# A change to a kernel

A Trainium2 kernel in raw Bass. Each change is traced through the code before it is run; then its result is given, and at the end why.

## The inputs

From the reference program:

~~~python
kernel_name = 'mk_macaron_d1_jaxref_r4_90f700'
~~~

The reference program's inputs, by name, type and shape:

~~~text
L0_attn_hidden: float32 [4, 1024, 256]
L0_attn_norm1_w: float32 [256]
L0_attn_norm2_w: float32 [256]
L0_attn_g_wq: float32 [256, 256]
L0_attn_g_kv_down: float32 [256, 64]
L0_attn_g_k_up: float32 [64, 64]
L0_attn_g_v_up: float32 [64, 64]
L0_attn_g_wo: float32 [256, 256]
L0_attn_l_wq: float32 [256, 256]
L0_attn_l_wk: float32 [256, 64]
L0_attn_l_wv: float32 [256, 64]
L0_attn_l_wo: float32 [256, 256]
L0_ffn_sim_matrix: float32 [256, 8]
L0_ffn_gates: float32 [8]
L0_ffn_q_proj: float32 [8, 256, 128]
L0_ffn_k_proj: float32 [8, 256, 128]
L0_ffn_v_proj: float32 [8, 256, 128]
L0_ffn_o_proj: float32 [8, 128, 256]
~~~

## The kernel

This version passes the check below. Parts that the changes do not touch are left out, as marked.

~~~python
import concourse.bass as bass
from concourse import mybir
from contextlib import ExitStack
P = 128
B, S, C = 4, 1024, 256
TILES = S // P
CT = C // P
HALF = 512
E, D = 8, 128
H, KVH, HD = 16, 4, 16
LAT = 64
WIN = 64
QK = (H + KVH) * HD
QKV = QK + KVH * HD
GW = LAT + H * HD
LW = QKV
AW = GW + LW + 2 * C
SPAN = P + WIN
XM = 4
PR = 6
STORE = 2
LAG = 2
MASKED = -30000.0
K_ID, K_NEG, K_WIN, K_TRI8, K_COS = 0, 128, 256, 256 + SPAN, 256 + SPAN + 64
K_TRI = K_COS + 4 * 64
K_ALL = K_TRI + 128
F32, F16, F32R, I32 = mybir.dt.float32, mybir.dt.float16, mybir.dt.float32r, mybir.dt.int32
ALU, ACT, AX = mybir.AluOpType, mybir.ActivationFunctionType, mybir.AxisListType
class Mem:
    def __init__(self, nc, ctx):
        def sb(name, shape, dt=F32):
            return ctx.enter_context(nc.sbuf_tensor(name, shape, dt))
        self.const = sb("const", [P, K_ALL])
# ... lines 34 to 39 left out
        self.o_hi = sb("o_hi", [P, E * C], F32R)
        self.o_lo = sb("o_lo", [P, E * C], F32R)
# ... lines 42 to 46 left out
        self.sig = sb("sig", [P, E])
        self.norm_w = sb("norm_w", [P, 2, CT])
        self.xa = sb("xa", [P, TILES, C])
        self.xb = sb("xb", [P, TILES, C])
        self.xn = sb("xn", [P, TILES, C])
# ... lines 52 to 54 left out
        self.stats = sb("stats", [P, TILES, 6])
        self.mv = sb("mv", [P, TILES, 2])
# ... lines 57 to 62 left out
        self.ps = ctx.enter_context(nc.psum_tensor("ps", [P, 8, HALF], F32))
    def at(self, name, word, n, dt=F32):
        words = n // 2 if dt == F16 else n
        assert (word + words) * 4 <= self.arena_bytes, (name, word + words)
        self.views += 1
        return self.nc.alloc_sbuf_tensor_at(f"{name}_{self.views}", [P, n], dt, offset=self.base + 4 * word, align_bytes=4)[:]
    def carve(self, *parts):
        word, views = 0, {}
        for name, n, dt in parts:
            views[name] = self.at(name, word, n, dt)
            word += n // 2 if dt == F16 else n
        return views
class Chain:
    def __init__(self, eng, sem):
        self.eng, self.sem, self.n = eng, sem, 0
    def done(self, ins):
        self.n += 1
        ins.then_inc(self.sem, 1)
    def wait(self):
        self.eng.wait_ge(self.sem, self.n)
    def link(self, ins):
        self.done(ins)
        self.wait()
def semaphores(nc, ctx, stage, names):
    return {name: ctx.enter_context(nc.semaphore(f"{stage}_{name}")) for name in names.split()}
def rsqrt(nc, chain, out, t, x):
    chain.link(nc.vector.tensor_scalar(t.bitcast(I32), x.bitcast(I32), 1, None, ALU.logical_shift_right))
    chain.link(nc.vector.tensor_scalar(out.bitcast(I32), t.bitcast(I32), -1.0, float(0x5F3759DF), ALU.mult, ALU.add))
    for _ in range(3):
        chain.link(nc.vector.scalar_tensor_tensor(t, out, -0.5, out, ALU.mult, ALU.mult))
        chain.link(nc.vector.tensor_tensor(t, t, x, ALU.mult))
        last = nc.vector.scalar_tensor_tensor(out, t, 1.5, out, ALU.add, ALU.mult)
        chain.link(last)
SETUP_SEMS = "x const w0 w1 w2 oo aw misc cast stage hi chain pchain pre sq exp"
def setup(nc, m, q, stored, ins):
    v = m.carve(("wst", 3 * E * CT * D, F32), ("ost", E * C, F32), ("ast", CT * AW, F32),
                ("sim", CT * E, F32), ("sq", CT * E, F32), ("ones", P, F32), ("gt", E, F32), ("rn", E, F32), ("rt", E, F32))
    wst = v["wst"].rearrange("p (w k d) -> p w k d", w=3, d=D)
    ast = v["ast"].rearrange("p (t n) -> p t n", t=CT)
    sim = v["sim"].rearrange("p (t e) -> p t e", t=CT)
    sq = v["sq"].rearrange("p (t e) -> p t e", t=CT)
    ones, gt, rn, rt = v["ones"], v["gt"], v["rn"], v["rt"]
    norm_ps = m.ps[:, 0, 0:E]
    with nc.Block() as block:
# ... lines 107 to 112 stand in the diff
            sp.dma_start(m.norm_w[:, 1, :], ins["L0_attn_norm2_w"].rearrange("(t p) -> p t", p=P),
                         allow_slow_non_contiguous=True).then_inc(q["misc"], 16)
            sp.dma_start(gt, ins["L0_ffn_gates"].partition_broadcast(P)).then_inc(q["misc"], 16)
            for i, n in enumerate(("q", "k", "v")):
# ... lines 117 to 123 stand in the diff
        def _(pool):
            chain = Chain(pool, q["pchain"])
            chain.done(nc.gpsimd.memset(m.zeros16[:], 0.0))
            nc.gpsimd.memset(ones, 1.0).then_inc(q["pre"], 1)
            pool.wait_ge(q["hi"], 4)
            nc.gpsimd.tensor_tensor(m.o_lo[:], v["ost"], m.o_hi[:].bitcast(F32), ALU.subtract)
# ... lines 130 to 137 left out
        def _(act):
            at = 0
            for name, n in (("L0_attn_g_kv_down", LAT), ("L0_attn_g_wq", C), ("L0_attn_l_wq", C), ("L0_attn_l_wk", KVH * HD),
                            ("L0_attn_l_wv", KVH * HD), ("L0_attn_g_wo", C), ("L0_attn_l_wo", C)):
                act.dma_start(ast[:, :, at:at + n], ins[name].rearrange("(t p) n -> p t n", p=P)).then_inc(q["aw"], 16)
                at += n
            act.dma_start(m.kv_up[:, 0:KVH * HD], ins["L0_attn_g_k_up"]).then_inc(q["aw"], 16)
            act.dma_start(m.kv_up[:, KVH * HD:], ins["L0_attn_g_v_up"]).then_inc(q["aw"], 16)
# ... lines 146 to 155 left out
        def _(dve):
            chain = Chain(dve, q["chain"])
            dve.wait_ge(q["misc"], 64)
            nc.vector.tensor_tensor(sq, sim, sim, ALU.mult).then_inc(q["sq"], 1)
            dve.wait_ge(q["const"], 16)
            nc.vector.tensor_copy(m.ident16[:], m.const[:, K_ID:K_ID + P])
            for j in range(2):
                nc.vector.tensor_scalar(m.win16[:, j, :], m.const[:, K_WIN:K_WIN + SPAN], -MASKED, MASKED, ALU.mult, ALU.add)
            nc.vector.tensor_scalar(m.tri16[:], m.const[:, K_TRI:K_TRI + P], -MASKED, MASKED, ALU.mult, ALU.add)
            dve.wait_ge(q["exp"], 1)
            chain.link(nc.vector.tensor_scalar(gt, gt, 1.0, None, ALU.add))
            chain.link(nc.vector.reciprocal(m.sig[:], gt))
            dve.wait_ge(q["stage"], 1)
            chain.link(nc.vector.tensor_scalar(gt, norm_ps, 1e-24, None, ALU.max))
            rsqrt(nc, chain, rn, rt, gt)
# ... lines 171 to 176 stand in the diff
            dve.wait_ge(q["aw"], 16 * 9)
            for t in range(CT):
                for i, (a, n) in enumerate(((0, GW), (GW, LW))):
                    nc.vector.tensor_scalar(ast[:, t, a:a + n], ast[:, t, a:a + n], m.norm_w[:, i, t:t + 1], None,
                                            ALU.mult).then_inc(q["cast"], 1)
            dve.wait_ge(q["hi"], 3)
            nc.vector.tensor_tensor(m.w_lo[:, 2], wst[:, 2], m.w_hi[:, 2].bitcast(F32), ALU.subtract)
            dve.wait_ge(q["hi"], 5)
            nc.vector.tensor_tensor(m.a_lo[:], ast, m.a_hi[:].bitcast(F32), ALU.subtract)
def clear(nc, q):
    ids = [s.num for s in q.values()]
    assert max(ids) - min(ids) == len(ids) - 1
# ... lines 189 to 203 stand in the diff
        done(nc.vector.tensor_scalar(out[:, t, :], x[:, t, :], m.mv[:, t, 0:1], rstd[:, t:t + 1],
                                     ALU.subtract, ALU.mult))
def normed_mean_square(nc, m, chain, out):
    rstd = m.small[:, 1, :]
    chain.link(nc.vector.tensor_tensor(out, m.mv[:, :, 1], rstd, ALU.mult))
    chain.link(nc.vector.tensor_tensor(out, out, rstd, ALU.mult))
def transpose_rows(nc, m, pe, src, h, ct, bank):
    for t in range(4):
        ins = nc.tensor.transpose(m.ps[:, bank, t * P:t * P + P], src[:, 4 * h + t, ct * P:ct * P + P],
                                  m.const[:, K_ID:K_ID + P])
    return ins
def three_pass(nc, out, w_hi, w_lo, x_hi, x_lo, first, last):
    nc.tensor.matmul(out, w_hi, x_hi, start=first, stop=False)
    nc.tensor.matmul(out, w_lo, x_hi, start=False, stop=False)
    return nc.tensor.matmul(out, w_hi, x_lo, start=False, stop=last)
def load_rows(sp, m, sem, x_dram, b):
    for h in range(2):
        sp.dma_start(m.xa[:, 4 * h:4 * h + 4, :],
                     x_dram[bass.ds(b, 1), h * HALF:(h + 1) * HALF, :].rearrange("b (t p) c -> p (b t) c", p=P)).then_inc(sem, 16)
def ffn(nc, m, q, stored, b, x_dram, out_dram, first):
    x, out = (m.xa, m.xb) if first else (m.xb, m.xb)
    v = m.carve(("xmh", XM * CT * HALF, F32R), ("xml", XM * CT * HALF, F32R), ("qt", S, F32), ("kt", S, F32),
                ("vt", HALF, F32), ("v", TILES * D, F32), ("p", 2 * S, F32), ("at_hi", S, F32R), ("at_lo", S, F32R),
                ("m16", TILES * E, F16), ("lg", TILES * E, F32), ("gated", TILES * E, F32), ("mask", TILES * E, F32),
# ... lines 228 to 234 stand in the diff
    vv = v["v"].rearrange("p (t d) -> p t d", t=TILES)
    pp = v["p"].rearrange("p (r n) -> p r n", r=2)
    te = lambda n: v[n].rearrange("p (t e) -> p t e", t=TILES)
    m16, lg, gated, mask, w, w2 = (te(n) for n in ("m16", "lg", "gated", "mask", "w", "w2"))
    qt, kt, vt, at_hi, at_lo, cnt, rsum, nmax, rinv = (v[n] for n in
        ("qt", "kt", "vt", "at_hi", "at_lo", "cnt", "rsum", "nmax", "rinv"))
    lg_t = v["p"][0:E, 0:S]
# ... lines 242 to 248 stand in the diff
    EARLY = 0
    AB = [7, 4]
    score_bank = lambda i: [7, 1][i % 2] if i < 4 else [4, 6][i % 2]
    probs_bank = lambda n: 0 if n < 4 else n % 2
    OB = [1, 0] * (2 * EARLY) + [2, 3] * (8 - 2 * EARLY) + [2, 3, 5, 6] * 4
# ... lines 254 to 256 left out
    before = [sum(len(chunks(j)) for j in range(i)) for i in range(TILES + 1)]
# ... lines 258 to 264 left out
            if name[0] in work:
                work[name[0]](int(name[1]))
    def add_scaled(engine, eng, chain, j):
        part = scaled[:, j % 2]
        eng.wait_ge(q["y"], 4 * j + 4)
# ... lines 270 to 283 stand in the diff
        @block.vector
        def _(dve):
            chain = Chain(dve, q["chain"])
            layernorm(nc, m, chain, x, m.xn, lambda ins: ins.then_inc(q["xln"], 1))
            normed_mean_square(nc, m, chain, ss)
            chain.link(nc.vector.tensor_scalar(ss, ss, float(C), 1e-24, ALU.mult, ALU.max))
            rsqrt(nc, chain, rn, m.small[:, 4, :], ss)
            for n in range(4):
                h, ct = divmod(n, 2)
                r = slice(h * HALF, (h + 1) * HALF)
# ... lines 294 to 331 stand in the diff
                dve.wait_ge(q["mb"], n + 1)
                if n >= XM:
                    dve.wait_ge(q["qkv"], n - XM + 1)
                mb = ps[:, MB[n % 2], :].unsqueeze(1).to_broadcast([P, CT, HALF])
                for o, i in ((xmh, m.xt_hi), (xml, m.xt_lo)):
                    nc.vector.tensor_tensor(o[:, n % XM], i[:, :, r].bitcast(F32), mb, ALU.mult).then_inc(q["xm"], 1)
            def row_max(i):
# ... lines 339 to 341 left out
                chain.link(nc.vector.tensor_tensor(dg, dg, m.const[:, K_NEG:K_NEG + P], ALU.add))
                nc.vector.tensor_reduce(nmax[:, i:i + 1], sc[:, 0:(i + 1) * P], AX.X, ALU.max, negate=True).then_inc(q["nm"], 1)
# ... lines 344 to 349 left out
            def attended_low(h):
                dve.wait_ge(q["ath"], h + 1)
                r = slice(h * HALF, (h + 1) * HALF)
                nc.vector.tensor_tensor(at_lo[:, r], ps[:, AB[h], :], at_hi[:, r].bitcast(F32), ALU.subtract).then_inc(q["atl"], 1)
            def add_outputs(j):
                dve.wait_ge(q["exp"], j + 1)
                if first and j == 0:
                    dve.wait_ge(stored, 16 * TILES // STORE)
                chain.link(nc.vector.reciprocal(rinv[:, j:j + 1], rsum[:, j:j + 1]))
                nc.vector.tensor_scalar(w2[:, j, :], w[:, j, :], rinv[:, j:j + 1], None, ALU.mult).then_inc(q["w2"], 1)
                dve.wait_ge(q["w2"], j + 1)
                for n, e in enumerate((0, 1, 4, 5)):
                    z = 4 * j + e // 2
                    if n % 2 == 0:
                        dve.wait_ge(q["zz"], z + 1)
                    src = x if e == 0 else out
# ... lines 366 to 383 stand in the diff
            for j in range(TILES - 1):
                add_scaled(nc.gpsimd, pool, chain, j)
        @block.scalar
        def _(act):
            for n in range(4):
                h, ct = divmod(n, 2)
                act.wait_ge(q["tr"], n + 1)
                nc.scalar.copy(m.xt_hi[:, ct, h * HALF:(h + 1) * HALF], ps[:, XB[n], :]).then_inc(q["hi"], 1)
# ... lines 392 to 398 stand in the diff
                act.wait_ge(q["qkv"], E * (h + 1))
                if h:
                    act.wait_ge(q["vt"], 1)
                nc.scalar.activation(qt[:, r], ps[:, QB[0], :], ACT.Copy, scale=float(D) ** -0.5).then_inc(q["ev"], 1)
                nc.scalar.copy(kt[:, r], ps[:, QB[1], :]).then_inc(q["ev"], 1)
# ... lines 404 to 407 left out
            def exponentials(i):
# ... lines 409 to 411 left out
                nc.scalar.activation(pp[:, i % 2, 0:(i + 1) * P], scores_of(i)[:, 0:(i + 1) * P], ACT.Exp, bias=nmax[:, i:i + 1],
                                     accum_out=rsum[:, i:i + 1]).then_inc(q["exp"], 1)
            def attended_high(h):
                act.wait_ge(q["pv"], h + 1)
                nc.scalar.copy(at_hi[:, h * HALF:(h + 1) * HALF], ps[:, AB[h], :]).then_inc(q["ath"], 1)
            def scale_outputs(j):
                act.wait_ge(q["w2"], j + 1)
                if j >= 2:
                    act.wait_ge(q["res"], j - 1)
                for e in (2, 3, 6, 7):
                    z = 4 * j + e // 2
                    if e % 2 == 0:
                        act.wait_ge(q["zz"], z + 1)
                    nc.scalar.activation(scaled[:, j % 2, e // 4 * 2 + e % 2, :], ps[:, OB[z], (e % 2) * C:(e % 2 + 1) * C], ACT.Copy,
                                         scale=w2[:, j, e:e + 1]).then_inc(q["y"], 1)
# ... lines 427 to 433 left out
        def _(pe):
# ... lines 435 to 437 left out
                transpose_rows(nc, m, pe, m.xn, h, ct, XB[n]).then_inc(q["tr"], 1)
            for h in range(2):
                pe.wait_ge(q["lo"], 2 * h + 2)
                for ct in range(CT):
                    r = slice(h * HALF, (h + 1) * HALF)
# ... lines 443 to 455 stand in the diff
                    last = nc.tensor.matmul(ps[:, MB[n % 2], t * P:(t + 1) * P], m16[:, 4 * h + t, e:e + 1].to_broadcast([P, P]),
                                            m.ident16[:], start=True, stop=True)
                last.then_inc(q["mb"], 1)
            def project(n):
# ... lines 460 to 463 left out
                for i in range(3):
                    for ct in range(CT):
                        last = three_pass(nc, ps[:, QB[i], :], m.w_hi[:, i, e * CT + ct], m.w_lo[:, i, e * CT + ct],
                                          xmh[:, n % XM, ct], xml[:, n % XM, ct], e == 0 and ct == 0, e == E - 1 and ct == CT - 1)
                last.then_inc(q["qkv"], 1)
            def values(h):
                pe.wait_ge(q["ev"], 3 * h + 3)
                for t in range(4):
                    last = nc.tensor.transpose(ps[:, VB[h], t * P:(t + 1) * P], vt[:, t * P:(t + 1) * P], m.const[:, K_ID:K_ID + P])
                last.then_inc(q["vt"], 1)
            def scores(i):
# ... lines 475 to 480 left out
                for a in range(0, n, HALF):
                    z = min(n, a + HALF)
                    last = nc.tensor.matmul(ps[:, score_bank(i) + a // HALF, 0:z - a], qt[:, i * P:(i + 1) * P], kt[:, a:z],
                                            start=True, stop=True)
                last.then_inc(q["s"], 1)
            def turn_probs(j):
# ... lines 487 to 492 left out
                for c, (k0, k1) in enumerate(chunks(j)):
# ... lines 494 to 496 left out
                    for k in range(k0, k1):
                        last = nc.tensor.transpose(ps[:, probs_bank(n), (k - k0) * P:(k - k0 + 1) * P],
                                                   pp[:, j % 2, k * P:(k + 1) * P], m.const[:, K_ID:K_ID + P])
                    last.then_inc(q["ptc"], 1)
            def attend(h):
# ... lines 502 to 505 left out
                for k in range(keys):
                    q0 = max(0, k - 4 * h) * P
                    last = nc.tensor.matmul(ps[:, AB[h], q0:HALF], vv[:, k, :], pt[h][:, k, q0:HALF], start=k == 0, stop=k == keys - 1)
                last.then_inc(q["pv"], 1)
            def outputs(j):
# ... lines 511 to 513 left out
                for ep in range(4):
                    z = 4 * j + ep
                    if OB[z] in OB[:z]:
                        last_use = z - 1 - OB[:z][::-1].index(OB[z])
                        pe.wait_ge(q["z" if last_use % 2 == 0 else "y"], 2 * (last_use // 2 + 1))
# ... lines 519 to 525 stand in the diff
                    mask_rows(n + 1)
                project(n)
                if n >= E:
                    run(work, early[n - E])
            run(work, late)
ATT_SEMS = ("chain pchain u ss rs tr hi lo lat latc pj qkv sqd rsq rsp qn khi hl va xb qkt qkc s e "
            "at att an tr2 hi2 lo2 o r used")
def attention(nc, m, q, local):
# ... lines 534 to 538 left out
    U = m.xa
# ... lines 540 to 549 left out
    pr = [v[name][:, i * 2 * HALF:(i + 1) * 2 * HALF].rearrange("p (j n) -> p j n", j=2) for name, i in place]
# ... lines 551 to 553 left out
    lat_t = m.at("lat", qt_word, S)[0:LAT, :]
    row_junk = m.at("junk", qt_word, TILES * C).rearrange("p (t c) -> p t c", t=TILES)
    at = [m.at_xt_lo[:, i, HALF:] for i in range(2)]
    ms, ss, rs, guess8 = (m.small[:, i, :] for i in (6, 2, 3, 4))
    rc = m.rc[:].rearrange("p (t h) -> p t h", t=4)
    ps, ps16 = m.ps, m.ps[:].bitcast(F16)
    cos = m.const[:, K_COS + 128 * local:K_COS + 128 * local + 64].rearrange("p (t f) -> p t f", t=TILES)
    sin = m.const[:, K_COS + 128 * local + 64:K_COS + 128 * local + 128].rearrange("p (t f) -> p t f", t=TILES)
    def rotary(h):
        r, shape = slice(HP * h, HP * h + HP), [P, HP, HS, HD // 2]
        pair = qkv[:, r, 0:QK].rearrange("p t (h f z) -> p t h f z", h=HS, z=2)
        to = rot[:, r, :].rearrange("p t (h f z) -> p t h f z", h=HS, z=2)
        cb, sb_ = (x[:, r, :].unsqueeze(2).to_broadcast(shape) for x in (cos, sin))
        return pair[:, :, :, :, 0], pair[:, :, :, :, 1], to, cb, sb_
    wo = GW + LW + (C if local else 0)
    XB, JB, LB = [0, 1, 6, 7], [2, 3], [4, 5]
    QKB = [6, 4, 5, 7, 0, 1] + 6 * [7]
# ... lines 571 to 577 left out
    SB, VB, AB = [0, 2], [4, 5], 6
    OB = [7, 7, 0, 1]
    steps, unit_end = [], []
    per = 1 if local else 2
    for h in range(2):
        for g in range(KVH):
            for k in range(4 * h + 4):
                a0, a1 = max(k * P, h * HALF), (h + 1) * HALF
                if local:
# ... lines 587 to 594 left out
    for i, n in enumerate(range(0, len(steps) + LAG * per, per)):
# ... lines 596 to 600 left out
        if n >= LAG * per:
            done = n - LAG * per + per
            plan.append(("p", done - per))
# ... lines 604 to 606 left out
            pending = [u for u, end in enumerate(unit_end) if end == done]
# ... lines 608 to 615 left out
    with nc.Block() as block:
        @block.gpsimd
        def _(pool):
            chain = Chain(pool, q["pchain"])
            chain.link(nc.gpsimd.memset(va, 0.0))
            chain.link(nc.gpsimd.memset(va[:, :, :, HD:HD + 1], 1.0))
            for h in range(2):
                r = slice(HP * h, HP * h + HP)
                pool.wait_ge(q["qkv"], HP * h + HP)
                even, odd, to, cb, sb_ = rotary(h)
                p1, p2 = (m.xn[:, i, :].rearrange("p t c -> p (t c)")[:, 0:HP * QK // 2].rearrange("p (t h f) -> p t h f", t=HP, h=HS)
                          for i in (slice(0, 4), slice(4, 8)))
                if h:
                    pool.wait_ge(q["rsp"], h)
                chain.done(nc.gpsimd.tensor_tensor(p1, even, sb_, ALU.mult))
                chain.link(nc.gpsimd.tensor_tensor(p2, odd, cb, ALU.mult))
                nc.gpsimd.tensor_tensor(to[:, :, :, :, 1], p1, p2, ALU.add).then_inc(q["rsp"], 1)
                nc.gpsimd.tensor_copy(va[:, r, :, 0:HD], qkv[:, r, QK:].rearrange("p t (g d) -> p t g d", d=HD)).then_inc(q["va"], 1)
            if local:
                for h in range(2):
                    r = slice(HP * h, HP * h + HP)
                    nc.gpsimd.tensor_tensor(m.xb[:, r, :], m.xb[:, r, :], U[:, r, :], ALU.add).then_inc(q["xb"], 1)
# ... lines 638 to 658 stand in the diff
                dve.wait_ge(q["qkv"], HP * h + HP)
                if h:
                    dve.wait_ge(q["rsq"], h)
                chain.done(nc.vector.tensor_tensor(t1, even, cb, ALU.mult))
                chain.link(nc.vector.tensor_tensor(t2, odd, sb_, ALU.mult))
                nc.vector.tensor_tensor(to[:, :, :, :, 0], t1, t2, ALU.subtract).then_inc(q["rsq"], 1)
            sums, guess, norms = (v[n_] for n_ in ("sums", "guess", "norms"))
            def head_sums(h):
                dve.wait_ge(q["sqd"], h + 1)
                chain.link(nc.vector.tensor_reduce(sums, squares[h].rearrange("p (n d) -> p n d", d=HD), AX.X, ALU.add))
            def head_norms(h):
                chain.link(nc.vector.tensor_scalar(sums, sums, 1.0 / HD, 1e-6, ALU.mult, ALU.add))
                rsqrt(nc, chain, norms, guess, sums)
# ... lines 672 to 674 left out
                for o, h0, hn in ((kn, H, KVH), (qn, 0, H)):
                    nc.vector.tensor_tensor(o.rearrange("p (t h) d -> p t h d", t=HP),
                                            rot[:, HP * h:HP * h + HP, h0 * HD:(h0 + hn) * HD].rearrange("p t (h d) -> p t h d", d=HD),
                                            nv[:, :, h0:h0 + hn].unsqueeze(3).to_broadcast([P, HP, hn, HD]), ALU.mult).then_inc(q["qn"], 1)
            def two_parts(h):
                dve.wait_ge(q["qn"], 2 * (h + 1))
                if h:
                    dve.wait_ge(q["qkt"], 6)
                    for z in range(2):
                        chain.done(nc.vector.tensor_copy(ke[:, :, z, 0:2, :], kn.unsqueeze(2).to_broadcast([P, HP * KVH, 2, HD])))
                else:
                    dve.wait_ge(q["khi"], 2)
                chain.link(nc.vector.tensor_copy(qe[:, :, 0::2, :], qn.unsqueeze(2).to_broadcast([P, HP * H, 2, HD])))
                for z in range(2):
                    nc.vector.tensor_tensor(ke[:, :, z, 2:4, :], kn.unsqueeze(2).to_broadcast([P, HP * KVH, 2, HD]),
                                            ke[:, :, z, 0:2, :], ALU.subtract).then_inc(q["hl"], 1)
                nc.vector.tensor_tensor(qe[:, :, 1::2, :], qn.unsqueeze(2).to_broadcast([P, HP * H, 2, HD]), qe[:, :, 0::2, :],
                                        ALU.subtract).then_inc(q["hl"], 1)
# ... lines 693 to 705 left out
            def unit_out(u):
# ... lines 707 to 709 left out
                nc.vector.tensor_copy(at[u % 2], ps[:, VB[u % 2], :]).then_inc(q["at"], 1)
            def unit_norm(u):
# ... lines 712 to 715 left out
                nc.vector.tensor_tensor(m.xn[:, 4 * h:4 * h + 4, g * 64:(g + 1) * 64].rearrange("p t (h d) -> p t h d", d=HD),
                                        a[:, :, :, 0:HD], rc.unsqueeze(3).to_broadcast([P, 4, 4, HD]), ALU.mult).then_inc(q["an"], 1)
            def take_rows(n):
                dve.wait_ge(q["tr2"], n + 1)
                r = slice(0, HALF)
                nc.vector.tensor_copy(m.xt_hi[:, n, r], ps[:, OB[0], :]).then_inc(q["hi2"], 1)
                dve.wait_ge(q["hi2"], n + 1)
                nc.vector.tensor_tensor(m.xt_lo[:, n, r], ps[:, OB[0], :], m.xt_hi[:, n, r].bitcast(F32), ALU.subtract).then_inc(q["lo2"], 1)
            def add_outputs(j):
                dve.wait_ge(q["o"], j + 1)
                both = slice(2 * j, 2 * j + 2)
                if local:
                    dve.wait_ge(q["xb"], j // 2 + 1)
# ... lines 729 to 734 stand in the diff
                nc.vector.tensor_tensor(m.xt_lo[:, ct, HALF:], ps[:, VB[ct], :], m.xt_hi[:, ct, HALF:].bitcast(F32),
                                        ALU.subtract).then_inc(q["lo2"], 1)
            for j in (2, 3):
                add_outputs(j)
        @block.scalar
        def _(act):
            def take_row_half(n):
                h, ct = divmod(n, 2)
# ... lines 743 to 754 stand in the diff
            act.wait_ge(q["rs"], 1)
            for h in range(2):
                if not local:
                    act.wait_ge(q["lat"], h + 1)
                    nc.scalar.copy(lat_t[:, h * HALF:(h + 1) * HALF], ps[0:LAT, LB[h], :]).then_inc(q["latc"], 1)
                for t in range(HP * h, HP * h + HP):
                    act.wait_ge(q["pj"], t + 1)
                    nc.scalar.activation(qkv[:, t, :], ps[:, JB[t % 2], 0:QKV], ACT.Copy, scale=rs[:, t:t + 1]).then_inc(q["qkv"], 1)
                act.wait_ge(q["qkv"], HP * h + HP)
                nc.scalar.activation(squares[h].rearrange("p (t n) -> p t n", t=HP), qkv[:, HP * h:HP * h + HP, 0:QK],
                                     ACT.Square).then_inc(q["sqd"], 1)
            act.wait_ge(q["qn"], 1)
            for z in range(2):
                nc.scalar.copy(ke[:, :, z, 0:2, :], kn.unsqueeze(2).to_broadcast([P, HP * KVH, 2, HD])).then_inc(q["khi"], 1)
# ... lines 769 to 774 left out
            def exponentials(n0):
                for n in range(n0, min(n0 + per, len(steps))):
# ... lines 777 to 780 left out
                    w_ = 2 * w if local else w
# ... lines 782 to 784 left out
            for ct in range(2):
                act.wait_ge(q["tr2"], ct + 3)
                nc.scalar.copy(m.xt_hi[:, ct, HALF:], ps[:, VB[ct], :]).then_inc(q["hi2"], 1)
        @block.tensor
        def _(pe):
            for n in range(4):
                h, ct = divmod(n, 2)
                if not local:
                    pe.wait_ge(q["u"], 4 * h + 4)
                transpose_rows(nc, m, pe, U, h, ct, XB[n]).then_inc(q["tr"], 1)
            for h in range(2):
                pe.wait_ge(q["lo"], 2 * h + 2)
                if not local:
                    r = slice(h * HALF, (h + 1) * HALF)
                    for ct in range(CT):
                        last = three_pass(nc, ps[:, LB[h], :], m.a_hi[:, ct, 0:P], m.a_lo[:, ct, 0:P], m.xt_hi[:, ct, r],
                                          m.xt_lo[:, ct, r], ct == 0, ct == CT - 1)
                    last.then_inc(q["lat"], 1)
                for t in range(4 * h, 4 * h + 4):
                    r = slice(t * P, (t + 1) * P)
                    if t >= 2:
                        pe.wait_ge(q["qkv"], t - 1)
                    c0, n = (GW, QKV) if local else (LAT, H * HD)
                    for ct in range(CT):
                        last = three_pass(nc, ps[:, JB[t % 2], 0:n], m.xt_hi[:, ct, r], m.xt_lo[:, ct, r],
                                          m.a_hi[:, ct, c0:c0 + n], m.a_lo[:, ct, c0:c0 + n], ct == 0, ct == CT - 1)
                    if not local:
                        pe.wait_ge(q["latc"], h + 1)
                        last = nc.tensor.matmul(ps[:, JB[t % 2], n:QKV], lat_t[:, r], m.kv_up[:], start=True, stop=True)
                    last.then_inc(q["pj"], 1)
            def turn_piece(j):
# ... lines 816 to 819 left out
                if kind == "q":
                    for i in range(H // 2):
                        n = (t % HP) * H + 2 * i
                        src = qe[:, n:n + 2].rearrange("p h s d -> p (h s d)")
                        last = nc.tensor.transpose(ps16[:, QKB[j], i * P:(i + 1) * P], src, m.ident16[:])
                else:
                    for i in range(2 * KVH):
                        src = ke[:, (t % HP) * KVH + i].rearrange("p z s d -> p (z s d)")
                        last = nc.tensor.transpose(ps16[:, QKB[j], i * P:(i + 1) * P], src, m.ident16[:])
                last.then_inc(q["qkt"], 1)
# ... lines 830 to 832 left out
            def scores(n0):
                g, h, k, a, q0, w, d = steps[n0]
                pe.wait_ge(q["qkc"], 6 * (h + 1))
                keys = slice(k * P, (k + 1) * P)
                for n in range(n0, n0 + per):
# ... lines 838 to 841 left out
                    for i in range(2):
                        rows = slice(64 * i, 64 * i + 64)
                        if local:
                            nc.tensor.matmul(ps[:, banks[i], 0:2 * w], m.ident16[:], m.win16[:, :, d:d + w], start=True, stop=False)
                            for j in range(2):
                                last = nc.tensor.matmul(ps[:, banks[i], j * w:(j + 1) * w], kt[rows, g, keys],
                                                        qt[rows, 2 * g + j, q0:q0 + w], start=False, stop=j == 1)
                        else:
                            c = 0
                            if d == 0:
                                c = P
                                nc.tensor.matmul(ps[:, banks[i], 0:P], m.ident16[:], m.tri16[:], start=True, stop=False)
                                last = nc.tensor.matmul(ps[:, banks[i], 0:P], kt[rows, g, keys], qt[rows, 2 * g + a, q0:q0 + P],
                                                        start=False, stop=True)
                            if c < w:
                                last = nc.tensor.matmul(ps[:, banks[i], c:w], kt[rows, g, keys], qt[rows, 2 * g + a, q0 + c:q0 + w],
                                                        start=True, stop=True)
                    last.then_inc(q["s"], 1)
            def products(n0):
                g, h, k, a, q0, w, d = steps[n0]
                u = h * KVH + g
                first = n0 == (unit_end[u - 1] if u else 0)
                if first and h and g == 0:
                    pe.wait_ge(q["va"], 2)
                if first and u >= 2:
                    pe.wait_ge(q["at"], u - 1)
                if first and local:
                    nc.tensor.matmul(ps[:, VB[u % 2], :], m.zeros16[:], m.zeros16[:].unsqueeze(1).to_broadcast([P, 4, P]),
                                     start=True, stop=True)
                pe.wait_ge(q["e"], n0 + per)
                for hd in range(4):
                    pair, i = divmod(hd, 2)
                    o = ps[32 * hd:32 * hd + 32, VB[u % 2], q0 - h * HALF:q0 - h * HALF + w]
                    if local:
                        last = nc.tensor.matmul(o, va[:, k, g, :], pr[n0 % PR][:, i, pair * w:(pair + 1) * w],
                                                start=False, stop=True, skip_group_check=True)
                    else:
                        last = nc.tensor.matmul(o, va[:, k, g, :], pr[(n0 + pair) % PR][:, i, 0:w], start=k == 0, stop=k == 4 * h + 3)
                last.then_inc(q["used"], per)
            def turn(u):
                pe.wait_ge(q["at"], u + 1)
                if u:
                    pe.wait_ge(q["an"], u)
                for t in range(4):
                    last = nc.tensor.transpose(ps[:, AB, t * P:(t + 1) * P], at[u % 2][:, t * P:(t + 1) * P], m.const[:, K_ID:K_ID + P])
                last.then_inc(q["att"], 1)
# ... lines 888 to 892 left out
            def outputs(j):
# ... lines 894 to 897 left out
                for t in (2 * j, 2 * j + 1):
                    r = slice(t * P, (t + 1) * P)
                    for ct in range(CT):
                        last = three_pass(nc, ps[:, OB[j], (t % 2) * C:(t % 2 + 1) * C], m.xt_hi[:, ct, r], m.xt_lo[:, ct, r],
                                          m.a_hi[:, ct, wo:wo + C], m.a_lo[:, ct, wo:wo + C], ct == 0, ct == CT - 1)
                last.then_inc(q["o"], 1)
# ... lines 904 to 910 left out
def build(nc, ins, out):
    ctx = ExitStack()
    with ctx:
# ... lines 914 to 918 left out
        x = ins["L0_attn_hidden"]
        setup(nc, m, qs, stored, ins)
        with nc.Fori(0, B) as b:
            ffn(nc, m, qf, stored, b, x, out, True)
            clear(nc, dict(qf, **qo))
            for local in (False, True):
                attention(nc, m, qa, local)
# ... lines 926 to 928 left out
        with nc.Block() as block:
            @block.sync
            def _(sp):
                sp.wait_ge(stored, 16 * TILES // STORE)
_INS = ["L0_attn_hidden", "L0_attn_norm1_w", "L0_attn_norm2_w", "L0_attn_g_wq", "L0_attn_g_kv_down", "L0_attn_g_k_up",
        "L0_attn_g_v_up", "L0_attn_g_wo", "L0_attn_l_wq", "L0_attn_l_wk", "L0_attn_l_wv", "L0_attn_l_wo", "L0_ffn_sim_matrix",
        "L0_ffn_gates", "L0_ffn_q_proj", "L0_ffn_k_proj", "L0_ffn_v_proj", "L0_ffn_o_proj"]
def constants():
# ... lines 937 to 939 left out
    c[:, K_ID:K_ID + P] = i == j
# ... lines 941 to 945 left out
    c[:, K_TRI8:K_TRI8 + E * E] = (e[None, :] < e[:, None]).astype(np.float32).reshape(1, -1)
# ... lines 947 to 952 left out
def kernel(**inputs):
# ... lines 954 to 957 left out
    arrays, ins = {}, {}
    for name in _INS:
        a = np.ascontiguousarray(inputs[name])
        arrays[f"in_{name}"] = a
        ins[name] = nc.dram_tensor(f"in_{name}", a.shape, mybir.dt.from_np(a.dtype), kind="ExternalInput").ap()
    arrays["in_const"] = constants()
    ins["const"] = nc.dram_tensor("in_const", (P, K_ALL), F32, kind="ExternalInput").ap()
    out = nc.dram_tensor("out_dram", (B, S, C), F32, kind="ExternalOutput").ap()
# ... lines 966 to 968 left out
~~~

## The check

Each version is built for the chip and then run in the instruction-level simulator with its race detector on. The run must end, and the outputs must be finite and agree with the reference within bounds. A version can fail by a data race, a semaphore race, a deadlock, NaN or inf, wrong values, a read of memory that it has not written, or a refusal by the build. The simulator fills memory that was never written with NaN and refuses most reads of bytes that still belong to an earlier tile. The race detector takes semaphore waits and drains, with what follows from them, as order. Queue order serves between TensorE's matmuls and transposes, except in the row-tile case below; on another engine it does not order a compute instruction's write after an earlier compute instruction's read, whatever the distance. It also counts as data races, when nothing orders them, two engines on one PSUM bank and 32-partition quadrant, reads included; two matmuls from different row tiles of one tiling mode into one bank and quadrant; and two Pool instructions in which different Q7 cores both read or both write the same 16 partitions, the cores being counted from each operand's start partition. A wait on an engine's compute instruction covers its earlier compute instructions. Most reads of SBUF or PSUM bytes last written under another tensor's name are refused, padding included.

## Change 1, to the kernel above

~~~diff
--- before.py
+++ after.py
@@ -107,6 +107,7 @@
         @block.sync
         def _(sp):
             sp.dma_start(m.const[:], ins["const"]).then_inc(q["const"], 16)
+            load_rows(sp, m, q["x"], ins["L0_attn_hidden"], 0)
             sp.dma_start(sim, ins["L0_ffn_sim_matrix"].rearrange("(t p) e -> p t e", p=P)).then_inc(q["misc"], 16)
             sp.dma_start(m.norm_w[:, 0, :], ins["L0_attn_norm1_w"].rearrange("(t p) -> p t", p=P),
                          allow_slow_non_contiguous=True).then_inc(q["misc"], 16)
@@ -117,7 +118,6 @@
                 sp.dma_start(wst[:, i], ins[f"L0_ffn_{n}_proj"].rearrange("e (t p) d -> p (e t) d", p=P)).then_inc(q[f"w{i}"], 16)
             sp.dma_start(v["ost"].rearrange("p (e c) -> p e c", e=E),
                          ins["L0_ffn_o_proj"].rearrange("e d c -> d e c")).then_inc(q["oo"], 16)
-            load_rows(sp, m, q["x"], ins["L0_attn_hidden"], 0)
             sp.sem_inc(stored, 16 * TILES // STORE)
             sp.wait_ge(q["x"], 32)
         @block.gpsimd
@@ -171,6 +171,8 @@
             chain.link(nc.vector.tensor_tensor(sim, sim, rn.unsqueeze(1).to_broadcast([P, CT, E]), ALU.mult))
             chain.link(nc.vector.tensor_copy(m.sn_hi[:], sim))
             chain.done(nc.vector.tensor_tensor(m.sn_lo[:], sim, m.sn_hi[:].bitcast(F32), ALU.subtract))
+            dve.wait_ge(q["x"], 32)
+            row_statistics(nc, m, chain, m.xa, range(TILES))
             for i in range(2):
                 dve.wait_ge(q["hi"], i + 1)
                 nc.vector.tensor_tensor(m.w_lo[:, i], wst[:, i], m.w_hi[:, i].bitcast(F32), ALU.subtract)
@@ -189,15 +191,15 @@
     nc.gpsimd.sem_clear(range(min(ids), max(ids) + 1))
     nc.all_engine_barrier()
 FFN_SEMS = ("x chain xln tr hi lo lt ltc lg m gmax gexp mb xm qkv ev vt v s nm exp ptc pte pv ath atl "
-            "zz z w2 y pchain res")
+            "zz z w2 y pchain res last_res")
+def row_statistics(nc, m, chain, x, tiles):
+    for t in tiles:
+        chain.done(nc.vector.bn_stats(m.stats[:, t, :], x[:, t, :]))
+    chain.wait()
+    for t in tiles:
+        chain.done(nc.vector.bn_aggr(m.mv[:, t, :], m.stats[:, t, :]))
 def layernorm(nc, m, chain, x, out, done):
     var, rstd, guess = (m.small[:, i, :] for i in (0, 1, 4))
-    for t in range(TILES):
-        chain.done(nc.vector.bn_stats(m.stats[:, t, :], x[:, t, :]))
-    chain.wait()
-    for t in range(TILES):
-        chain.done(nc.vector.bn_aggr(m.mv[:, t, :], m.stats[:, t, :]))
-    chain.wait()
     chain.link(nc.vector.tensor_scalar(var, m.mv[:, :, 1], 1e-5, None, ALU.add))
     rsqrt(nc, chain, rstd, guess, var)
     for t in range(TILES):
@@ -228,7 +230,6 @@
                 ("w", TILES * E, F32), ("w2", TILES * E, F32), ("cnt", TILES, F32), ("rsum", TILES, F32),
                 ("nmax", TILES, F32), ("rinv", TILES, F32), ("g", TILES * E * E, F32),
                 ("pt0", 4 * HALF, F32))
-    v["eq"] = m.at("eq", 0, TILES * E * E)
     xmh = v["xmh"].rearrange("p (r t n) -> p r t n", r=XM, t=CT)
     xml = v["xml"].rearrange("p (r t n) -> p r t n", r=XM, t=CT)
     pt = [v["pt0"].rearrange("p (k n) -> p k n", n=HALF), m.at("pt1", 0, TILES * HALF).rearrange("p (k n) -> p k n", n=HALF)]
@@ -242,7 +243,7 @@
     ps = m.ps
     ss, rn = m.small[:, 2, :], m.small[:, 3, :]
     XB = [0, 1, 4, 5]
-    LT, LG = [6, 7], 2
+    LT, LG = [6, 7], [2, 1]
     MB = [2, 3]
     QB = [4, 5, 6]
     VB = [0, 3]
@@ -270,14 +271,18 @@
         chain.link(engine.tensor_tensor(part[:, 0:2, :], part[:, 0:2, :], part[:, 2:4, :], ALU.add))
         chain.link(engine.tensor_tensor(part[:, 0, :], part[:, 0, :], part[:, 1, :], ALU.add))
         eng.wait_ge(q["z"], 4 * j + 4)
-        engine.tensor_tensor(out[:, j, :], out[:, j, :], part[:, 0, :], ALU.add).then_inc(q["res"], 1)
+        engine.tensor_tensor(out[:, j, :], out[:, j, :], part[:, 0, :], ALU.add).then_inc(q["last_res" if j == TILES - 1 else "res"], 1)
     with nc.Block() as block:
         @block.sync
         def _(sp):
             if not first:
                 load_rows(sp, m, q["x"], x_dram, (b + 1) % B)
                 for i in range(0, TILES, STORE):
-                    sp.wait_ge(q["res"], i + STORE)
+                    if i + STORE < TILES:
+                        sp.wait_ge(q["res"], i + STORE)
+                    else:
+                        sp.wait_ge(q["res"], TILES - 1)
+                        sp.wait_ge(q["last_res"], 1)
                     sp.dma_start(out_dram[bass.ds(b, 1), i * P:(i + STORE) * P, :].rearrange("b (t p) c -> p (b t) c", p=P),
                                  out[:, i:i + STORE, :]).then_inc(stored, 16)
                 sp.wait_ge(q["x"], 32)
@@ -294,38 +299,40 @@
                 dve.wait_ge(q["hi"], n + 1)
                 nc.vector.tensor_tensor(m.xt_lo[:, ct, r], ps[:, XB[n], :], m.xt_hi[:, ct, r].bitcast(F32),
                                         ALU.subtract).then_inc(q["lo"], 1)
-            dve.wait_ge(q["lg"], 1)
-            full = [P, TILES, E]
-            cube = [P, TILES, E, E]
-            chain.link(nc.vector.tensor_tensor(lg, ps[:, LG, 0:TILES * E].rearrange("p (t e) -> p t e", t=TILES),
-                                               rn.unsqueeze(2).to_broadcast(full), ALU.mult))
-            chain.link(nc.vector.tensor_tensor(lg, lg, m.sig[:].unsqueeze(1).to_broadcast(full), ALU.subtract))
-            chain.done(nc.vector.tensor_scalar(gated, lg, 0.0, None, ALU.max))
-            chain.done(nc.vector.tensor_scalar(mask, lg, 0.0, None, ALU.is_gt))
-            g = v["g"].rearrange("p (t e j) -> p t e j", t=TILES, e=E)
-            eq = v["eq"].rearrange("p (t e j) -> p t e j", t=TILES, e=E)
-            le, lj = lg.unsqueeze(3).to_broadcast(cube), lg.unsqueeze(2).to_broadcast(cube)
-            chain.done(nc.vector.tensor_tensor(g, lj, le, ALU.is_gt))
-            chain.link(nc.vector.tensor_tensor(eq, lj, le, ALU.is_equal))
-            lower = m.const[:, K_TRI8:K_TRI8 + 64].rearrange("p (e j) -> p e j", e=E).unsqueeze(1).to_broadcast(cube)
-            chain.link(nc.vector.tensor_tensor(eq, eq, lower, ALU.mult))
-            chain.link(nc.vector.tensor_tensor(g, g, eq, ALU.add))
-            chain.done(nc.vector.tensor_reduce(w2, g, AX.X, ALU.add))
-            chain.done(nc.vector.tensor_reduce(cnt, mask, AX.X, ALU.add))
-            chain.link(nc.vector.tensor_reduce(nmax, gated, AX.X, ALU.max))
-            chain.done(nc.vector.tensor_scalar(w2, w2, 2.0, None, ALU.is_lt))
-            chain.done(nc.vector.tensor_tensor(gated, gated, nmax.unsqueeze(2).to_broadcast(full), ALU.subtract))
-            chain.link(nc.vector.tensor_scalar(cnt, cnt, 0.0, None, ALU.is_equal))
-            chain.link(nc.vector.tensor_tensor(w2, w2, cnt.unsqueeze(2).to_broadcast(full), ALU.mult))
-            chain.link(nc.vector.tensor_tensor(mask, mask, w2, ALU.max))
-            nc.vector.tensor_copy(m16, mask).then_inc(q["m"], 1)
+            full, cube = [P, 4, E], [P, 4, E, E]
+            def route(h):
+                r = slice(4 * h, 4 * h + 4)
+                lgh, gh, mh, wh, ch, nh = lg[:, r], gated[:, r], mask[:, r], w2[:, r], cnt[:, r], nmax[:, r]
+                dve.wait_ge(q["lg"], h + 1)
+                chain.link(nc.vector.tensor_tensor(lgh, ps[:, LG[h], 0:4 * E].rearrange("p (t e) -> p t e", t=4),
+                                                   rn[:, r].unsqueeze(2).to_broadcast(full), ALU.mult))
+                chain.link(nc.vector.tensor_tensor(lgh, lgh, m.sig[:].unsqueeze(1).to_broadcast(full), ALU.subtract))
+                chain.done(nc.vector.tensor_scalar(gh, lgh, 0.0, None, ALU.max))
+                chain.done(nc.vector.tensor_scalar(mh, lgh, 0.0, None, ALU.is_gt))
+                g = v["g"].rearrange("p (t e j) -> p t e j", t=TILES, e=E)[:, 0:4]
+                eq = v["g"].rearrange("p (t e j) -> p t e j", t=TILES, e=E)[:, 4:8]
+                le, lj = lgh.unsqueeze(3).to_broadcast(cube), lgh.unsqueeze(2).to_broadcast(cube)
+                chain.done(nc.vector.tensor_tensor(g, lj, le, ALU.is_gt))
+                chain.link(nc.vector.tensor_tensor(eq, lj, le, ALU.is_equal))
+                lower = m.const[:, K_TRI8:K_TRI8 + 64].rearrange("p (e j) -> p e j", e=E).unsqueeze(1).to_broadcast(cube)
+                chain.link(nc.vector.tensor_tensor(eq, eq, lower, ALU.mult))
+                chain.link(nc.vector.tensor_tensor(g, g, eq, ALU.add))
+                chain.done(nc.vector.tensor_reduce(wh, g, AX.X, ALU.add))
+                chain.done(nc.vector.tensor_reduce(ch, mh, AX.X, ALU.add))
+                chain.link(nc.vector.tensor_reduce(nh, gh, AX.X, ALU.max))
+                chain.done(nc.vector.tensor_scalar(wh, wh, 2.0, None, ALU.is_lt))
+                chain.done(nc.vector.tensor_tensor(gh, gh, nh.unsqueeze(2).to_broadcast(full), ALU.subtract))
+                chain.link(nc.vector.tensor_scalar(ch, ch, 0.0, None, ALU.is_equal))
+                chain.link(nc.vector.tensor_tensor(wh, wh, ch.unsqueeze(2).to_broadcast(full), ALU.mult))
+                chain.link(nc.vector.tensor_tensor(mh, mh, wh, ALU.max))
+                nc.vector.tensor_copy(m16[:, r], mh).then_inc(q["m"], 1)
             def routing_weights():
                 dve.wait_ge(q["gexp"], 1)
                 chain.link(nc.vector.tensor_tensor(w, w, mask, ALU.mult))
                 chain.link(nc.vector.tensor_reduce(cnt, w, AX.X, ALU.add))
                 chain.link(nc.vector.reciprocal(cnt, cnt))
                 chain.link(nc.vector.tensor_scalar(cnt, cnt, 0.5, None, ALU.mult))
-                chain.link(nc.vector.tensor_tensor(w, w, cnt.unsqueeze(2).to_broadcast(full), ALU.mult))
+                chain.link(nc.vector.tensor_tensor(w, w, cnt.unsqueeze(2).to_broadcast([P, TILES, E]), ALU.mult))
             def masked(n):
                 h, e = divmod(n, E)
                 r = slice(h * HALF, (h + 1) * HALF)
@@ -366,18 +373,32 @@
                     nc.vector.scalar_tensor_tensor(out[:, j, :], ps[:, OB[z], (e % 2) * C:(e % 2 + 1) * C], w2[:, j, e:e + 1],
                                                    src[:, j, :], ALU.mult, ALU.add).then_inc(q["z"], 1)
                     dve.wait_ge(q["z"], 4 * j + n + 1)
+                if first and j >= 2:
+                    statistics(j - 2)
             def other_outputs(j):
                 add_scaled(nc.vector, dve, chain, j)
+            def statistics(j):
+                dve.wait_ge(*((q["res"], j + 1) if j < TILES - 1 else (q["last_res"], 1)))
+                row_statistics(nc, m, chain, out, [j])
             work = {"s": row_max, "t": take_probs, "a": attended_low, "o": add_outputs, "O": other_outputs}
+            route(0)
             for n in range(E + 2):
                 masked(n)
-                if n == 2:
+                if n == 1:
+                    route(1)
+                if n == 3:
                     routing_weights()
             for e in range(E):
                 run(work, early[e])
                 if E + e + 2 < 2 * E:
                     masked(E + e + 2)
+                elif e == E - 1 and not first:
+                    dve.wait_ge(q["x"], 32)
+                    row_statistics(nc, m, chain, m.xa, range(TILES))
             run(work, late + " O7")
+            if first:
+                statistics(TILES - 2)
+                statistics(TILES - 1)
         @block.gpsimd
         def _(pool):
             chain = Chain(pool, q["pchain"])
@@ -392,7 +413,7 @@
             for h in range(2):
                 act.wait_ge(q["lt"], h + 1)
                 nc.scalar.copy(lg_t[:, h * HALF:(h + 1) * HALF], ps[0:E, LT[h], :]).then_inc(q["ltc"], 1)
-            act.wait_ge(q["m"], 1)
+            act.wait_ge(q["m"], 2)
             nc.scalar.activation(w, gated, ACT.Exp).then_inc(q["gexp"], 1)
             def projected(h):
                 r = slice(h * HALF, (h + 1) * HALF)
@@ -443,13 +464,16 @@
                     last = three_pass(nc, ps[0:E, LT[h], :], m.sn_hi[:, ct], m.sn_lo[:, ct], m.xt_hi[:, ct, r], m.xt_lo[:, ct, r],
                                       ct == 0, ct == CT - 1)
                 last.then_inc(q["lt"], 1)
-            for t in range(TILES):
-                if t % 4 == 0:
-                    pe.wait_ge(q["ltc"], t // 4 + 1)
-                last = nc.tensor.transpose(ps[:, LG, t * E:(t + 1) * E], lg_t[:, t * P:(t + 1) * P], m.const[0:E, K_ID:K_ID + E])
-            last.then_inc(q["lg"], 1)
+            for h in range(2):
+                pe.wait_ge(q["ltc"], h + 1)
+                for t in range(4):
+                    last = nc.tensor.transpose(ps[:, LG[h], t * E:(t + 1) * E], lg_t[:, h * HALF + t * P:h * HALF + (t + 1) * P],
+                                               m.const[0:E, K_ID:K_ID + E])
+                last.then_inc(q["lg"], 1)
             def mask_rows(n):
                 h, e = divmod(n, E)
+                if e == 0:
+                    pe.wait_ge(q["m"], h + 1)
                 if n >= 2:
                     pe.wait_ge(q["xm"], 2 * (n - 1))
                 for t in range(4):
@@ -519,7 +543,6 @@
                     r, c = slice(j * P, (j + 1) * P), slice(2 * ep * C, (2 * ep + 2) * C)
                     three_pass(nc, ps[:, OB[z], :], at_hi[:, r], at_lo[:, r], m.o_hi[:, c], m.o_lo[:, c], True, True).then_inc(q["zz"], 1)
             work = {"v": values, "s": scores, "t": turn_probs, "a": attend, "o": outputs}
-            pe.wait_ge(q["m"], 1)
             mask_rows(0)
             for n in range(2 * E):
                 if n + 1 < 2 * E:
@@ -638,21 +661,24 @@
         @block.vector
         def _(dve):
             chain = Chain(dve, q["chain"])
-            if local:
-                dve.wait_ge(q["ss"], TILES)
-                chain.link(nc.vector.tensor_scalar(ms, ss, 1.0 / C, 1e-6, ALU.mult, ALU.add))
-            else:
+            def row_scales():
+                rsqrt(nc, chain, rs, guess8, ms)
+                dve.sem_inc(q["rs"], 1)
+            if not local:
                 layernorm(nc, m, chain, m.xb, U, lambda ins: ins.then_inc(q["u"], 1))
                 normed_mean_square(nc, m, chain, ms)
                 chain.link(nc.vector.tensor_scalar(ms, ms, 1e-6, None, ALU.add))
-            rsqrt(nc, chain, rs, guess8, ms)
-            dve.sem_inc(q["rs"], 1)
+                row_scales()
             for n in range(4):
                 h, ct = divmod(n, 2)
                 r = slice(h * HALF, (h + 1) * HALF)
                 dve.wait_ge(q["hi"], n + 1)
                 nc.vector.tensor_tensor(m.xt_lo[:, ct, r], ps[:, XB[n], :], m.xt_hi[:, ct, r].bitcast(F32),
                                         ALU.subtract).then_inc(q["lo"], 1)
+            if local:
+                dve.wait_ge(q["ss"], TILES)
+                chain.link(nc.vector.tensor_scalar(ms, ss, 1.0 / C, 1e-6, ALU.mult, ALU.add))
+                row_scales()
             def rope(h):
                 even, odd, to, cb, sb_ = rotary(h)
                 t1, t2 = (rot_t[:, i * HP * QK // 2:(i + 1) * HP * QK // 2].rearrange("p (t h f) -> p t h f", t=HP, h=HS) for i in range(2))
@@ -729,6 +755,9 @@
                 to = m.xb if local else U
                 nc.vector.tensor_tensor(to[:, both, :], to[:, both, :], ps[:, OB[j], :].rearrange("p (t c) -> p t c", t=2),
                                         ALU.add).then_inc(q["r"], 1)
+                if local:
+                    dve.wait_ge(q["r"], j + 1)
+                    row_statistics(nc, m, chain, m.xb, (2 * j, 2 * j + 1))
             follow({"u": unit_out, "t": unit_norm, "w": two_parts, "q": take_piece, "x": take_rows, "o": add_outputs})
             for ct in range(2):
                 dve.wait_ge(q["hi2"], ct + 3)
@@ -743,12 +772,11 @@
                 act.wait_ge(q["tr"], n + 1)
                 nc.scalar.copy(m.xt_hi[:, ct, h * HALF:(h + 1) * HALF], ps[:, XB[n], :]).then_inc(q["hi"], 1)
             if local:
-                for t in range(TILES):
-                    nc.scalar.activation(row_junk[:, t, :], U[:, t, :], ACT.Square, accum_out=ss[:, t:t + 1]).then_inc(q["ss"], 1)
-                    if t % 4 == 3:
-                        take_row_half(t // 4)
-                for n in range(2, 4):
-                    take_row_half(n)
+                for h in range(2):
+                    for n in (2 * h, 2 * h + 1):
+                        take_row_half(n)
+                    for t in range(4 * h, 4 * h + 4):
+                        nc.scalar.activation(row_junk[:, t, :], U[:, t, :], ACT.Square, accum_out=ss[:, t:t + 1]).then_inc(q["ss"], 1)
             else:
                 for n in range(4):
                     take_row_half(n)
~~~

### Trace

1. The diff, in order.
 - Setup SP: `load_rows` moves up behind the const DMA; it touches `m.xa` and `x`.
 - Setup DVE: `x` wait, then `row_statistics` on `m.xa`; touches `stats`, `mv`, `chain`.
 - `layernorm` loses its bn work and the `chain.wait()` after it; `last_res` is added.
 - `v["eq"]` at word 0 goes; `LG` becomes `[2, 1]`.
 - `add_scaled` sends row tile 7 to `last_res`; SP waits follow.
 - Routing is split into `route(0)` and `route(1)`, counted by `lg` and `m`.
 - New `statistics(j)` in the first ffn; statistics of `m.xa` in the second.
 - ACT waits `m` 2; PE splits the logit transposes and puts the `m` waits in `mask_rows`.
 - Attention: row scales after `lo` for local; local `add_outputs` computes statistics; ACT interleaves squares and copies.

2. Setup. `misc` still receives four DMAs for the wait of 64. `x` receives 32, and both SP and DVE wait for 32, the full count of both loads. `row_statistics` increments `chain` eight times, waits, then issues eight `bn_aggr` with no closing wait. Their reader is `layernorm` in the next block. Does the block end order them? The setup's last DVE instruction writes `m.a_lo` with no increment at all, and PE reads it stages later with no semaphore for it, so the block exit orders completion. The same holds for `chain` increments pending before `clear`, which also comes after the block.

3. Who owns `mv` at each `layernorm`? First ffn, b=0: setup's statistics of `m.xa`. Global attention normalises `m.xb`: the first ffn's `statistics(0..7)` on `out`, which is `m.xb`. Second ffn, `x = m.xb`: the local attention's four pairs, rows 0 to 7. First ffn, b≥1: the second ffn's statistics of the reloaded `m.xa`. All four have eight rows written. Are writes of `mv` ordered after the reads in the same block? The readers in `layernorm` and `normed_mean_square` precede a `chain.link`, whose wait covers earlier DVE instructions. `stats` rows are written once per block, so no overwrite after a read occurs inside a block.

4. `res` and `last_res`. Pool adds j=0..6, giving `res` 7. SP waits 2, 4, 6, then 7 with `last_res` 1. ACT waits `j - 1`, at most 6. Each semaphore has one incrementing engine. `clear` takes all of `qf`, so the new name is cleared; it is appended in one consecutive list, so the contiguity assertion keeps its shape.

5. `statistics(j-2)` inside `add_outputs(j)`: can DVE block on something behind itself? It waits for Pool's add j-2, which needs `y` and `z` of 4(j-1). `z` of that count came from DVE earlier. For `y`, take j=2: DVE has passed `zz` for z=10, so PE passed ep=1, z=9, bank 3, last use z=7, which required `y` ≥ 2*(3+1)=8. ACT has finished both j=0 and j=1. For j=5, z=21 uses bank 3, last use 17, and needs `y` ≥ 18, more than the 16 wanted. For j=7, z=29 has last use 25, so `y` ≥ 26 against 24. Pool then needs only its own order. After `O7`, tile 6 waits `res` 7 and tile 7 waits `last_res` 1, which DVE's own add gives. No cycle.

6. Second ffn: the `elif` is met only at e=7, when `E + e + 2` is 17; e=6 does neither. The wait is `x` 32 from loads SP issued first with no wait. `m.xa` is not otherwise written there. Closed.

7. Route on PE. `LG[0]` is bank 2, `LG[1]` bank 1. Bank 1 held `XB[1]`; PE has waited `lo` 4, after which both the ACT copy and the DVE subtraction of it are complete. The h=0 transposes wait `ltc` 1 and read words 0..511 of `lg_t`, while ACT may still write 512..1023: disjoint. ACT then reads bank 7 and PE writes bank 2. DVE in `route(0)` reads bank 2 while PE writes bank 1. `mask_rows(0)` writes bank 2 only after `m` 1, whose increment follows the read of `LG[0]`. `mask_rows(1)` uses bank 3. Bank 1's next writers are scores and probabilities, run from n ≥ 8, after `mask_rows(8)` waited `m` 2. No shared bank is unordered.

8. Deadlock at the start? DVE: route(0), masked(0), masked(1), route(1), masked(2). PE: `mask_rows(0)` on `m` 1, `mask_rows(1)` free, `project(0)`, `mask_rows(2)` on `xm` 2, all supplied before route(1). `lg` 2 needs nothing from route(0). ACT waits `m` 2 before `gexp` and then `projected`; `routing_weights` at n=3 follows route(1). masked(4) wants `qkv` 1 from project(0)'s side, whose banks 4, 5, 6 are free after `lo` 4 and `ltc` 2. `mask_rows(8)` wants `m` 2, already given. It ends.

9. Routing data. The old `eq` lay at word 0, over `xmh`; route(1) now runs after masked(0) and masked(1) wrote `xmh`. Would `eq` clobber it? No: `eq` is rows 4..7 of `g`, words 256..511, and `g` rows 0..3 the first 256, under one name. route(1) rewrites `g` after two links, covering route(0)'s reads. Slices of `lg`, `gated`, `mask`, `w2`, `cnt`, `nmax`, `m16` are disjoint by h. PE reads `m16` tiles 0..3 while DVE writes 4..7. ACT reads `gated` at `m` 2, when both halves are done. Cube shapes `[P,4,E,E]` match their broadcasts. Inside `route`, each dependent read follows a link: `g` and `eq` before `eq*lower`, `wh` and `ch` before their use via `nh`'s link, `gh` subtraction before `m`.

10. `routing_weights` overwrites `cnt`, last read by the linked product in route(1), and broadcasts to the full eight tiles explicitly, since `full` shrank. Closed.

11. Local attention. ACT: halves 0,1, squares 0..3, halves 2,3, squares 4..7. PE transposes need no wait locally; DVE performs four `lo`, then waits `ss` 8, then gives `rs`, on which ACT waits only after its squares. PE reaches t=2 waiting `qkv` 1, later than `rs`. No cycle. `row_junk` shares words with `qt`; the `qt` data can exist only after `qkv`, itself after `rs` and so after `ss` 8. Global order is unchanged.

12. Local `add_outputs`: `r` rises one per call and DVE waits `j + 1`, then reads `m.xb` tiles 2j and 2j+1. Pool's additions to those tiles were waited through `xb`. Nothing rewrites them after.

13. Weighing: no fault was met. The riskiest new access is the read of `m.mv` without a chain wait in the following stage, closed by the block exit that `m.a_lo` already relies on; next is `eq`, closed by its move into `v["g"]`. The forecast is a pass, with slight doubt from the omitted schedule strings.

Verdict before the run: it passes the check (chance of passing: 88 in 100).

### Result

The version passed the check.

## Why change 1 passed

A near version failed with a semaphore race:

~~~text
SemaphoreRace: DVE (I-651) waits for semaphore $180 ffn_res >= 7, which can be met by Pool (I-708) (incremented it to 7) and also by DVE (I-649) (incremented it to 8): on hardware the wait may pass after either.
~~~

From that version to this one:

~~~diff
--- before.py
+++ after.py
@@ -192,5 +192,5 @@
     nc.all_engine_barrier()
 FFN_SEMS = ("x chain xln tr hi lo lt ltc lg m gmax gexp mb xm qkv ev vt v s nm exp ptc pte pv ath atl "
-            "zz z w2 y pchain res")
+            "zz z w2 y pchain res last_res")
 def row_statistics(nc, m, chain, x, tiles):
     for t in tiles:
@@ -272,5 +272,5 @@
         chain.link(engine.tensor_tensor(part[:, 0, :], part[:, 0, :], part[:, 1, :], ALU.add))
         eng.wait_ge(q["z"], 4 * j + 4)
-        engine.tensor_tensor(out[:, j, :], out[:, j, :], part[:, 0, :], ALU.add).then_inc(q["res"], 1)
+        engine.tensor_tensor(out[:, j, :], out[:, j, :], part[:, 0, :], ALU.add).then_inc(q["last_res" if j == TILES - 1 else "res"], 1)
     with nc.Block() as block:
         @block.sync
@@ -279,5 +279,9 @@
                 load_rows(sp, m, q["x"], x_dram, (b + 1) % B)
                 for i in range(0, TILES, STORE):
-                    sp.wait_ge(q["res"], i + STORE)
+                    if i + STORE < TILES:
+                        sp.wait_ge(q["res"], i + STORE)
+                    else:
+                        sp.wait_ge(q["res"], TILES - 1)
+                        sp.wait_ge(q["last_res"], 1)
                     sp.dma_start(out_dram[bass.ds(b, 1), i * P:(i + STORE) * P, :].rearrange("b (t p) c -> p (b t) c", p=P),
                                  out[:, i:i + STORE, :]).then_inc(stored, 16)
@@ -375,5 +379,5 @@
                 add_scaled(nc.vector, dve, chain, j)
             def statistics(j):
-                dve.wait_ge(q["res"], j + 1)
+                dve.wait_ge(*((q["res"], j + 1) if j < TILES - 1 else (q["last_res"], 1)))
                 row_statistics(nc, m, chain, out, [j])
             work = {"s": row_max, "t": take_probs, "a": attended_low, "o": add_outputs, "O": other_outputs}
~~~

The easiest place to break was `statistics(TILES - 2)`, which runs on DVE after `other_outputs(7)`. It must know that Pool has finished `out` tile 6. In the near version `add_scaled` incremented `res` on both engines: Pool for j=0..6, DVE for j=7. DVE then waited for `res >= 7`.

ACT's `act.wait_ge(q["res"], j - 1)` at j=7 puts Pool's first six increments before the last `y`, and so before DVE's increment. Nothing orders Pool's seventh. Six from Pool plus one from DVE already makes 7, with tile 6 unfinished. The message names this: Pool "(incremented it to 7)" and DVE "(incremented it to 8)" can each meet the wait.

The line that keeps this version right is `then_inc(q["last_res" if j == TILES - 1 else "res"], 1)`. `res` 7 now means all seven Pool adds, and `statistics` takes tile 7 from `last_res`. SP's final store waits for both.

The kernel before the change also mixed the engines on `res`, but had no wait for 7. Its waits up to 6 were covered by ACT's wait, and its last was for all 8.

The deciding rule, that a wait may not be reachable by different unordered increments, comes from the message. A bad early pass on a chip was not run.

The trace in hindsight. The forecast was right. Step 4 decided it: `res` receives 7 from Pool alone, and "Each semaphore has one incrementing engine". Step 5 adds that tile 6 waits `res` 7 and tile 7 waits `last_res` 1. Neither spells out the six-plus-one count that a shared semaphore would allow, and step 13 ranks `m.mv` and `eq` as the riskiest places instead. The bank reuse in step 5 recounts to `y` 8, 18 and 26 against 4, 16 and 24. Steps 5, 7, 8 and 11 rest partly on left-out lines: the schedule, the waits in `project` and `outputs`, and the use of `qt`. The pass settles those doubts for the simulator only.

To carry over. When a change adds a wait for an intermediate value of a semaphore that two engines increment, count every mix of increments that reaches the value, and check that there is only one and that the awaited one is in it.
